# A change to a kernel

A Trainium2 kernel in Tile for eight cores. Each change is traced through the code before it is run; then its result is given, and at the end why.

## The inputs

From the reference program:

~~~python
kernel_name = 'mk_adaln_d1_jaxref_r8_0be8da'
~~~

The reference program's inputs, by name, type and shape, before any split over the cores:

~~~text
L0_attn_x: bfloat16 [8, 512, 128]
L0_attn_pre_norm_w: bfloat16 [128]
L0_attn_conv_w: bfloat16 [128, 1, 4]
L0_attn_conv_b: bfloat16 [128]
L0_attn_w_a: bfloat16 [128, 128]
L0_attn_w_i: bfloat16 [128, 128]
L0_attn_w_v: bfloat16 [128, 128]
L0_attn_out_proj_w: bfloat16 [128, 128]
L0_attn_decay_bias: bfloat16 [128]
L0_attn_ffn_norm_w: bfloat16 [128]
L0_attn_w_gate_up: bfloat16 [1024, 128]
L0_attn_w_down: bfloat16 [128, 512]
L0_ffn_gamma: bfloat16 [128]
L0_ffn_beta: bfloat16 [128]
L0_ffn_Wr: bfloat16 [128, 8]
L0_ffn_br: bfloat16 [8]
L0_ffn_W1: bfloat16 [8, 128, 512]
L0_ffn_b1: bfloat16 [8, 512]
L0_ffn_W2: bfloat16 [8, 512, 128]
L0_ffn_b2: bfloat16 [8, 128]
L0_c: bfloat16 [8, 128]
L0_wmod: bfloat16 [128, 768]
~~~

## The kernel

This version passes the check below.

~~~python
from contextlib import ExitStack
from concourse import mybir
from concourse.masks import make_identity
F32 = mybir.dt.float32
BF = mybir.dt.bfloat16
ALU = mybir.AluOpType
ACT = mybir.ActivationFunctionType
AX = mybir.AxisListType
ET = mybir.EngineType
ALL = ("core_a", "core_b", "hbm")
LNEXP = "natural_log_exp_and_others"
def input_shard_spec():
    return {"L0_attn_x": (ALL, None, None), "L0_c": (ALL, None)}
def kernel(tc, ins, outs):
    nc = tc.nc
    pe, act, dve, pool, sp = nc.tensor, nc.scalar, nc.vector, nc.gpsimd, nc.sync
    out = outs[0]
    g = lambda k: ins[k][(slice(None),) * len(ins[k].shape)]
    with ExitStack() as es:
        sb = es.enter_context(tc.sbuf_pool(name="sb", bufs=1))
        ps = es.enter_context(tc.psum_pool(name="ps", bufs=1))
        def S(shape, dt, name):
            return sb.tile(shape, dt, name=name)
        def bank(tag, bufs, shape=(128, 512), dt=F32):
            return ps.tile(list(shape), dt, name=tag, tag=tag, bufs=bufs)
        W = lambda: bank("w", 4)
        TR = lambda: bank("tr", 1, (128, 512), BF)
        HV = lambda t_, h: t_[:, 256 * h:256 * h + 256]
        es.enter_context(tc.manual_schedule(engines={ET.PE, ET.Activation, ET.DVE, ET.Pool, ET.SP}))
        def load(t_, src):
            sp.dma_start(out=t_, in_=src)
        def col(k):
            t_ = S([128, 1], BF, "c_" + k)
            src = g(k)
            load(t_[:], src.rearrange("a d -> d a") if len(src.shape) == 2 else src.rearrange("(d a) -> d a", a=1))
            return t_
        x_sb = S([128, 2, 2, 128], BF, "x_sb")
        xv = g("L0_attn_x")[0].rearrange("(h p j) d -> p h j d", p=128, j=2)
        load(x_sb[:, 0], xv[:, 0])
        cT = col("L0_c")
        wmod = S([128, 768], BF, "wmod")
        load(wmod[:, 0:256], g("L0_wmod")[:, 0:256])
        load(x_sb[:, 1], xv[:, 1])
        wq = S([128, 3, 128], BF, "wq")
        for i, k in enumerate(["L0_attn_w_v", "L0_attn_w_a", "L0_attn_w_i"]):
            load(wq[:, i, :], g(k))
        cw = S([128, 4], BF, "cw")
        load(cw[:], g("L0_attn_conv_w").rearrange("d a k -> d (a k)"))
        pnw = col("L0_attn_pre_norm_w")
        load(wmod[:, 256:768], g("L0_wmod")[:, 256:768])
        cvb = col("L0_attn_conv_b")
        dcb = col("L0_attn_decay_bias")
        wo = S([128, 128], BF, "wo")
        load(wo[:], g("L0_attn_out_proj_w"))
        wgu = S([128, 2, 4, 128], BF, "wgu")
        load(wgu[:], g("L0_attn_w_gate_up").rearrange("(h p c) d -> p h c d", h=2, c=4))
        fnw = col("L0_attn_ffn_norm_w")
        wd = S([128, 128, 4], BF, "wd")
        load(wd[:], g("L0_attn_w_down").rearrange("d (p c) -> d p c", c=4))
        w1 = S([128, 8, 128, 4], BF, "w1")
        w2 = S([128, 8, 4, 128], BF, "w2")
        b1 = S([128, 8, 4], BF, "b1")
        load(w2[:, 0:4], g("L0_ffn_W2")[0:4].rearrange("e (p c) h -> p e c h", c=4))
        load(b1[:], g("L0_ffn_b1").rearrange("e (p c) -> p e c", c=4))
        load(w2[:, 4:8], g("L0_ffn_W2")[4:8].rearrange("e (p c) h -> p e c h", c=4))
        b2 = S([8, 128], BF, "b2")
        load(b2[:], g("L0_ffn_b2"))
        load(w1[:, 0:4], g("L0_ffn_W1")[0:4].rearrange("e d (p c) -> d e p c", c=4))
        gam = col("L0_ffn_gamma")
        bet = col("L0_ffn_beta")
        wr = S([128, 8], BF, "wr")
        load(wr[:], g("L0_ffn_Wr"))
        br = S([1, 8], BF, "br")
        load(br[:], g("L0_ffn_br").rearrange("(a e) -> a e", a=1))
        load(w1[:, 4:8], g("L0_ffn_W1")[4:8].rearrange("e d (p c) -> d e p c", c=4))
        act.preload_act_table_set(LNEXP)
        om = S([128, 128], BF, "om")
        dve.memset(om[:], 1.0 / 128)
        junk = S([128, 256], BF, "junk")
        dve.memset(junk[:], 0.0)
        ident = S([128, 128], BF, "ident")
        make_identity(nc, ident[:])
        identf = S([128, 128], F32, "identf")
        pool.tensor_copy(identf[:], ident[:])
        eln = S([128, 1], F32, "eln")
        dve.memset(eln[:], 1e-5)
        erm = S([128, 1], F32, "erm")
        dve.memset(erm[:], 1e-6)
        hnT = S([128, 515], BF, "hnT")
        dve.memset(hnT[:, 0:3], 0.0)
        ones1 = S([1, 128], BF, "ones1")
        dve.memset(ones1[:], 1.0)
        ones8 = S([8, 8], F32, "ones8")
        dve.memset(ones8[:], 1.0)
        onesc = S([128, 256], F32, "onesc")
        pool.memset(onesc[:], 1.0)
        RBf = S([128, 8 * 33], BF, "RBf")
        pool.memset(RBf[:], 0.0)
        RB = RBf[:, 0:256].rearrange("p (e c q) -> p e c q", e=8, c=4)
        def warm(n, cols=256):
            t_ = bank("jk", 1)
            for _ in range(n):
                pe.matmul(t_[:, 0:cols], om[:], junk[:, 0:cols], start=True, stop=True)
        warm(13)
        xs = lambda h, j: x_sb[:, h, j, :]
        mv = S([128, 2, 2, 2], F32, "mv")
        st = S([128, 2, 2, 6], F32, "st")
        lnv = S([128, 2, 2], F32, "lnv")
        rs = S([128, 2, 2], F32, "rs")
        z = S([128, 2, 2, 128], F32, "z")
        ce_ = S([128, 1], F32, "ce_")
        sc_ = S([128, 1], BF, "sc_")
        mod = S([128, 6], F32, "mod")
        sa, ca, ga, sb_, cb, gb = [mod[:, i:i + 1] for i in range(6)]
        def stats(h):
            for j in range(2):
                dve.bn_stats(st[:, h, j, :], xs(h, j))
            for j in range(2):
                dve.bn_aggr(mv[:, h, j, :], st[:, h, j, :])
        def rstd(h):
            act.activation(lnv[:, h], mv[:, h, :, 1], ACT.Ln, bias=eln[:])
            act.activation(rs[:, h], lnv[:, h], ACT.Exp, scale=-0.5)
        hT = S([128, 512], F32, "hT")
        hb = S([128, 512], BF, "hb")
        sq = S([128, 512], BF, "sq")
        lnr = S([128, 512], F32, "lnr")
        R = S([128, 512], F32, "R")
        tj = lambda ap: ap.rearrange("d (p j) -> d j p", j=2)
        zps = [None, None]
        def znorm(h):
            for j in range(2):
                dve.tensor_scalar(z[:, h, j], xs(h, j), mv[:, h, j, 0:1], rs[:, h, j:j + 1], op0=ALU.subtract, op1=ALU.mult)
        def ztr(h):
            zps[h] = W()
            for j in range(2):
                pe.transpose(zps[h][:, j * 128:(j + 1) * 128], z[:, h, j], identf[:])
        def hmod(h):
            dve.tensor_scalar(tj(HV(hT, h)), zps[h][:, 0:256].rearrange("d (j p) -> d j p", j=2), ca, sa, op0=ALU.mult, op1=ALU.add)
        def rms(h, src, dst, eps, lnt, Rt):
            mp_ = W()
            pe.matmul(mp_[:, 0:256], om[:], HV(dst, h), start=True, stop=True)
            act.activation(HV(lnt, h), mp_[:, 0:256], ACT.Ln, bias=eps[:])
            act.activation(HV(Rt, h), HV(lnt, h), ACT.Exp, scale=-0.5)
        stats(0)
        act.activation(ce_[:], cT[:], ACT.Exp, scale=-1.0)
        rstd(0)
        dve.tensor_scalar(ce_[:], ce_[:], 1.0, None, op0=ALU.add)
        dve.reciprocal(ce_[:], ce_[:])
        dve.tensor_tensor(sc_[:], ce_[:], cT[:], op=ALU.mult)
        mp = W()
        mpb = bank("xo", 2)
        def modcol(i, o):
            one = i in (1, 4)
            pe.matmul(o, wmod[:, 128 * i:128 * i + 128], sc_[:], start=True, stop=not one)
            if one:
                pe.matmul(o, ones1[:], ones1[:, 0:1], start=False, stop=True)
        for i in range(2):
            modcol(i, mp[:, i:i + 1])
        znorm(0)
        ztr(0)
        dve.tensor_copy(mod[:, 0:2], mp[:, 0:2])
        for j in range(2):
            dve.bn_stats(st[:, 1, j, :], xs(1, j))
        for j in range(2):
            dve.bn_aggr(mv[:, 1, j, :], st[:, 1, j, :])
        rstd(1)
        hmod(0)
        act.activation(HV(sq, 0), HV(hT, 0), ACT.Square)
        wqp = TR()
        for j in range(3):
            pe.transpose(wqp[:, j * 128:(j + 1) * 128], wq[:, j, :], ident[:])
        wqT = S([128, 3, 128], BF, "wqT")
        act.copy(wqT[:].rearrange("p a b -> p (a b)"), wqp[:, 0:384])
        warm(4)
        znorm(1)
        rms(0, None, sq, erm, lnr, R)
        warm(1)
        ztr(1)
        warm(1)
        for i in range(2, 6):
            modcol(i, mpb[:, i:i + 1])
        scw = S([128, 4], F32, "scw")
        dve.tensor_tensor(scw[:], cw[:], pnw[:].to_broadcast([128, 4]), op=ALU.mult)
        wk = S([128, 4, 3, 128], BF, "wk")
        def taps(k):
            dve.tensor_scalar(wk[:, k].rearrange("p a b -> p (a b)"), wqT[:].rearrange("p a b -> p (a b)"), scw[:, k:k + 1], None, op0=ALU.mult)
        taps(0)
        hmod(1)
        act.activation(HV(sq, 1), HV(hT, 1), ACT.Square)
        taps(1)
        dve.tensor_tensor(hnT[:, 3:259], HV(hT, 0), HV(R, 0), op=ALU.mult)
        taps(2)
        taps(3)
        dve.tensor_copy(mod[:, 2:6], mpb[:, 2:6])
        bias = S([128, 3], F32, "bias")
        warm(3)
        bp = W()
        for j in range(3):
            pe.matmul(bp[:, j:j + 1], wqT[:, j, :], cvb[:], start=True, stop=True)
        rms(1, None, sq, erm, lnr, R)
        sgn = S([128, 2], F32, "sgn")
        m2 = mod[:, 2:6:3]
        pool.tensor_scalar(sgn[:], m2, 0.0, 2.0, op0=ALU.is_ge, op1=ALU.mult)
        pool.tensor_scalar(sgn[:], sgn[:], -1.0, None, op0=ALU.add)
        pool.tensor_tensor(m2, m2, sgn[:], op=ALU.mult)
        pool.tensor_scalar(m2, m2, 0.25, None, op0=ALU.max)
        pool.tensor_tensor(m2, m2, sgn[:], op=ALU.mult)
        gbc = S([128, 128], BF, "gbc")
        pool.tensor_copy(gbc[:], gb.to_broadcast([128, 128]))
        sgc = S([128, 1], BF, "sgc")
        pool.tensor_tensor(sgc[:], gb, sb_, op=ALU.mult)
        gc = S([128, 1], F32, "gc")
        pool.tensor_tensor(gc[:], gb, cb, op=ALU.mult)
        sbc = S([128, 1], BF, "sbc")
        pool.tensor_copy(sbc[:], sb_)
        Cm = S([128, 128], BF, "Cm")
        pool.tensor_tensor(Cm[:], ident[:], om[:], op=ALU.subtract)
        dga = S([128, 128], BF, "dga")
        pool.tensor_scalar(dga[:], ident[:], ga, None, op0=ALU.mult)
        for h in range(2):
            pool.tensor_copy(HV(hb, h), HV(hT, h))
        dve.tensor_copy(bias[:], bp[:, 0:3])
        dve.tensor_tensor(bias[:, 1:2], bias[:, 1:2], dcb[:], op=ALU.add)
        a = S([128, 512], F32, "a")
        ig = S([128, 512], F32, "ig")
        vb = S([128, 512], F32, "vb")
        iv = S([128, 512], F32, "iv")
        a2 = S([128, 512], F32, "a2")
        def gate(h, j, q):
            for k in range(4):
                pe.matmul(q[:, 0:256], wk[:, k, j, :], hnT[:, k + 256 * h:k + 256 * h + 256], start=(k == 0), stop=(k == 3))
            return q
        qa0 = gate(0, 1, W())
        qi0 = gate(0, 2, W())
        qv0 = gate(0, 0, bank("tr", 1))
        dve.tensor_tensor(hnT[:, 259:515], HV(hT, 1), HV(R, 1), op=ALU.mult)
        dve.tensor_scalar(HV(vb, 0), qv0[:, 0:256], bias[:, 0:1], None, op0=ALU.add)
        qa1 = gate(1, 1, W())
        qi1 = gate(1, 2, W())
        qv1 = gate(1, 0, bank("tr", 1))
        gp = bank("xo", 2)
        pe.matmul(gp[:, 0:128], gbc[:], ident[:], start=True, stop=True)
        pe.matmul(gp[0:1, 128:256], sgc[:], ident[:], start=True, stop=True)
        pe.matmul(gp[:, 256:257], Cm[:], sbc[:], start=True, stop=True)
        wop = bank("xo", 2)
        pe.matmul(wop[:, 0:128], wo[:], ident[:], start=True, stop=True)
        pe.matmul(wop[:, 128:256], wo[:], dga[:], start=True, stop=True)
        gbb = S([128, 128], BF, "gbb")
        sgb = S([1, 128], BF, "sgb")
        csb = S([128, 1], F32, "csb")
        woT = S([128, 2, 128], BF, "woT")
        act.activation(HV(a, 0), qa0[:, 0:256], ACT.Sigmoid, bias=bias[:, 1:2])
        act.activation(HV(a, 1), qa1[:, 0:256], ACT.Sigmoid, bias=bias[:, 1:2])
        act.activation(HV(ig, 0), qi0[:, 0:256], ACT.Sigmoid, bias=bias[:, 2:3])
        act.activation(HV(ig, 1), qi1[:, 0:256], ACT.Sigmoid, bias=bias[:, 2:3])
        act.preload_act_table_set("sqrt_and_others")
        ac = S([128, 512], F32, "ac")
        cd = S([128, 512], F32, "cd")
        w = S([128, 512], F32, "w_")
        s_ = S([128, 512], F32, "s_")
        rec = S([128, 512], BF, "rec")
        def decay(h):
            dve.tensor_scalar(HV(ac, h), HV(a, h), 1e-10, None, op0=ALU.max)
            for n in range(4):
                c0 = 256 * h + 64 * n
                dve.tensor_tensor_scan(cd[:, c0:c0 + 64], ac[:, c0:c0 + 64], onesc[:, 0:64], 1e10, op0=ALU.mult, op1=ALU.mult)
        for h in range(2):
            pool.tensor_tensor(HV(a2, h), HV(a, h), HV(a, h), op=ALU.mult)
        dve.tensor_scalar(HV(vb, 1), qv1[:, 0:256], bias[:, 0:1], None, op0=ALU.add)
        decay(0)
        dve.tensor_copy(gbb[:], gp[:, 0:128])
        dve.tensor_copy(csb[:], gp[:, 256:257])
        decay(1)
        for h in range(2):
            pool.tensor_tensor(HV(iv, h), HV(vb, h), HV(ig, h), op=ALU.mult)
        wguT = S([128, 2, 4, 128], BF, "wguT")
        wdT = S([128, 4, 128], BF, "wdT")
        fnwf = S([128, 1], F32, "fnwf")
        gbe = S([128, 2], F32, "gbe")
        b1f = S([128, 8, 4], F32, "b1f")
        wgp = []
        for hf in range(2):
            p_ = ps.tile([128, 512], BF, name="xo", tag="xo", bufs=2)
            wgp.append(p_)
            for c in range(4):
                pe.transpose(p_[:, c * 128:(c + 1) * 128], wgu[:, hf, c, :], ident[:])
        wdp = bank("tr", 1)
        for c in range(4):
            pe.matmul(wdp[:, c * 128:(c + 1) * 128], wd[:, :, c], dga[:], start=True, stop=True)
        warm(12)
        for h in range(2):
            act.activation(HV(w, h), HV(a2, h), ACT.Sqrt, scale=-1.0, bias=1.0)
        act.preload_act_table_set(LNEXP)
        for h in range(2):
            dve.scalar_tensor_tensor(HV(cd, h), HV(cd, h), 1.0, HV(iv, h), op0=ALU.min, op1=ALU.mult)
            if h == 0:
                dve.tensor_copy(woT[:].rearrange("p a b -> p (a b)"), wop[:, 0:256])
                dve.tensor_copy(sgb[:], gp[0:1, 128:256])
            dve.scalar_tensor_tensor(HV(s_, h), HV(w, h), 1e-4, HV(cd, h), op0=ALU.max, op1=ALU.mult)
            if h == 0:
                dve.tensor_tensor_scan(HV(rec, 0), HV(ac, 0), HV(s_, 0), 0.0, op0=ALU.mult, op1=ALU.add)
        dve.tensor_tensor_scan(HV(rec, 1), HV(ac, 1), HV(s_, 1), rec[:, 255:256], op0=ALU.mult, op1=ALU.add)
        pool.tensor_copy(gbe[:, 0:1], gam[:])
        pool.tensor_copy(gbe[:, 1:2], bet[:])
        pool.tensor_copy(b1f[:], b1[:])
        pool.tensor_copy(fnwf[:], fnw[:])
        Mcb = S([128, 128], BF, "Mcb")
        pool.tensor_scalar(RBf[:].rearrange("p (e k) -> p e k", k=33)[:, :, 0:32:8], b1[:], 0.0, None, op0=ALU.max)
        w2g = S([128, 8, 4, 128], BF, "w2g")
        for e in range(8):
            pool.tensor_tensor(w2g[:, e], w2[:, e], gbb[:].unsqueeze(1).to_broadcast([128, 4, 128]), op=ALU.mult)
        sq2 = S([128, 512], BF, "sq2")
        lnr2 = S([128, 512], F32, "lnr2")
        R2 = S([128, 512], F32, "R2")
        hn2T = S([128, 512], BF, "hn2T")
        x1s, xos = [], []
        for h in range(2):
            x1 = W()
            x1s.append(x1)
            pe.matmul(x1[:, 0:256], ident[:], HV(hb, h), start=True, stop=False)
            pe.matmul(x1[:, 0:256], woT[:, 0], HV(rec, h), start=False, stop=True)
            act.activation(HV(sq2, h), x1[:, 0:256], ACT.Square)
            warm(3)
            dve.tensor_scalar(wguT[:, h].rearrange("p a b -> p (a b)"), wgp[h][:], fnwf[:], None, op0=ALU.mult)
            rms(h, None, sq2, erm, lnr2, R2)
            warm(3)
            dve.tensor_tensor(HV(hn2T, h), x1[:, 0:256], HV(R2, h), op=ALU.mult)
        dgc = S([128, 128], BF, "dgc")
        dve.tensor_scalar(dgc[:], ident[:], gc[:], None, op0=ALU.mult)
        dve.tensor_scalar(Mcb[:], Cm[:], cb, None, op0=ALU.mult)
        dve.tensor_copy(wdT[:].rearrange("p a b -> p (a b)"), wdp[:])
        for h in range(2):
            xo = bank("xo", 2)
            xos.append(xo)
            pe.matmul(xo[:, 0:256], dga[:], HV(hb, h), start=True, stop=False)
            for j in range(2):
                pe.matmul(tj(xo[:, 0:256])[:, j, :], xs(h, j), ident[:], start=False, stop=False)
            pe.matmul(xo[:, 0:256], woT[:, 1], HV(rec, h), start=False, stop=False)
        act.preload_act_table_set("silu_and_others")
        av = S([128, 4, 512], BF, "av")
        xob = S([128, 512], BF, "xob")
        cp = bank("tr", 1)
        ces = [(e, c) for e in range(8) for c in range(4)]
        def cemm(n):
            for _ in range(n):
                e, c = ces.pop(0)
                pe.matmul(cp[0:8, 0:128], RB[:, e, c, :], w2g[:, e, c, :], start=(e + c == 0), stop=(e == 7 and c == 3))
        sq3 = S([128, 512], BF, "sq3")
        lnr3 = S([128, 512], F32, "lnr3")
        R3 = S([128, 512], F32, "R3")
        zb = S([128, 512], BF, "zb")
        sq4 = S([128, 512], BF, "sq4")
        lnr4 = S([128, 512], F32, "lnr4")
        R4 = S([128, 512], F32, "R4")
        xh = S([128, 512], BF, "xh")
        xnT = S([128, 512], BF, "xnT")
        hc, hd, m3, m4 = [None, None], [None, None], [None, None], [None, None]
        def b2_hc(h):
            hc[h] = W()
            pe.matmul(hc[h][:, 0:256], Cm[:], HV(xob, h), start=True, stop=True)
        def b2_sq3(h):
            act.activation(HV(sq3, h), hc[h][:, 0:256], ACT.Square)
            m3[h] = W()
            pe.matmul(m3[h][:, 0:256], om[:], HV(sq3, h), start=True, stop=True)
        def b2_ln3(h):
            act.activation(HV(lnr3, h), m3[h][:, 0:256], ACT.Ln, bias=eln[:])
        def b2_exp3(h):
            act.activation(HV(R3, h), HV(lnr3, h), ACT.Exp, scale=-0.5)
            dve.tensor_tensor(HV(zb, h), hc[h][:, 0:256], HV(R3, h), op=ALU.mult)
            hd[h] = W()
            pe.matmul(hd[h][:, 0:256], Mcb[:], HV(zb, h), start=True, stop=True)
        def b2_sq4(h):
            act.activation(HV(sq4, h), hd[h][:, 0:256], ACT.Square, bias=csb[:])
            m4[h] = W()
            pe.matmul(m4[h][:, 0:256], om[:], HV(sq4, h), start=True, stop=True)
        def b2_ln4(h):
            act.activation(HV(lnr4, h), m4[h][:, 0:256], ACT.Ln, bias=eln[:])
        def b2_exp4(h):
            act.activation(HV(R4, h), HV(lnr4, h), ACT.Exp, scale=-0.5)
            dve.scalar_tensor_tensor(HV(xh, h), hd[h][:, 0:256], csb[:], HV(R4, h), op0=ALU.add, op1=ALU.mult)
            dve.tensor_scalar(HV(xnT, h), HV(xh, h), gbe[:, 0:1], gbe[:, 1:2], op0=ALU.mult, op1=ALU.add)
        for h in range(2):
            for c in range(4):
                gp = W()
                pe.matmul(gp[:, 0:256], wguT[:, 0, c, :], HV(hn2T, h), start=True, stop=True)
                pe.matmul(gp[:, 256:512], wguT[:, 1, c, :], HV(hn2T, h), start=True, stop=True)
                sl = sb.tile([128, 256], F32, name="sl", tag="sl", bufs=3)
                act.activation(sl[:], gp[:, 0:256], ACT.Silu)
                dve.tensor_tensor(HV(av[:, c], h), sl[:], gp[:, 256:512], op=ALU.mult)
                if h == 1 and c == 2:
                    for c_ in range(4):
                        pe.matmul(xos[0][:, 0:256], wdT[:, c_, :], HV(av[:, c_], 0), start=False, stop=(c_ == 3))
                if h == 1 and c == 2:
                    act.copy(HV(xob, 0), xos[0][:, 0:256])
                    b2_hc(0)
        b2_sq3(0)
        act.preload_act_table_set(LNEXP)
        for c in range(4):
            pe.matmul(xos[1][:, 0:256], wdT[:, c, :], HV(av[:, c], 1), start=False, stop=(c == 3))
        warm(2)
        tk = lambda ap, h, j: tj(HV(ap, h))[:, j, :]
        cemm(4)
        b2_ln3(0)
        act.copy(HV(xob, 1), xos[1][:, 0:256])
        b2_hc(1)
        cemm(4)
        b2_exp3(0)
        b2_sq3(1)
        cemm(6)
        b2_sq4(0)
        b2_ln3(1)
        cemm(4)
        b2_ln4(0)
        b2_exp3(1)
        cemm(14)
        b2_exp4(0)
        ce = S([8, 128], F32, "ce")
        cb2 = S([8, 128], F32, "cb2")
        dd = S([8, 128], BF, "dd")
        dve.tensor_copy(ce[:], cp[0:8, 0:128])
        dve.tensor_tensor(cb2[:], b2[:], gbb[0:8, :], op=ALU.mult)
        dve.tensor_tensor(cb2[:], ce[:], cb2[:], op=ALU.add)
        tp = bank("tr", 1)
        pe.matmul(tp[0:8, 0:128], ones8[:], cb2[:], start=True, stop=True)
        dve.tensor_tensor(dd[:], tp[0:8, 0:128], ce[:], op=ALU.subtract)
        lg = S([128, 4, 8], F32, "lg")
        t8 = S([128, 4, 8], F32, "t8")
        G = S([128, 4, 8], F32, "G")
        mk = S([128, 4, 8], F32, "mk")
        sm = S([128, 4], F32, "sm")
        GT = S([8, 512], BF, "GT")
        bc = lambda ap: ap.to_broadcast([128, 2, 8])
        def router_logits(h):
            lp = bank("tr", 1)
            for j in range(2):
                pe.matmul(lp[:, j * 8:j * 8 + 8], tk(xnT, h, j), wr[:], start=True, stop=False)
                pe.matmul(lp[:, j * 8:j * 8 + 8], ones1[:], br[:], start=False, stop=True)
            s2 = slice(2 * h, 2 * h + 2)
            dve.tensor_copy(lg[:, s2].rearrange("p a b -> p (a b)"), lp[:, 0:16])
            for j in range(2):
                dve.max(t8[:, 2 * h + j], lg[:, 2 * h + j])
            dve.tensor_tensor(mk[:, s2], lg[:, s2], bc(t8[:, s2, 1:2]), op=ALU.is_ge)
            dve.tensor_tensor(lg[:, s2], lg[:, s2], bc(t8[:, s2, 0:1]), op=ALU.subtract)
        def router_exp(h):
            s2 = slice(2 * h, 2 * h + 2)
            act.activation(G[:, s2], lg[:, s2], ACT.Exp)
        def router_gates(h):
            s2 = slice(2 * h, 2 * h + 2)
            dve.reduce_sum(sm[:, s2], G[:, s2], axis=AX.X)
            dve.reciprocal(sm[:, s2], sm[:, s2])
            dve.tensor_tensor(G[:, s2], G[:, s2], mk[:, s2], op=ALU.mult)
            dve.tensor_tensor(G[:, s2], G[:, s2], bc(sm[:, s2].unsqueeze(2)), op=ALU.mult)
        h1s = {}
        osb = S([128, 4, 128], BF, "osb")
        acc = S([128, 4, 128], F32, "acc")
        def cols(hs):
            return (0, 512) if len(hs) == 2 else (256 * hs[0], 256 * hs[0] + 256)
        def up_(e, hs, on_dve=(2,), before=None):
            lo, hi = cols(hs)
            h1 = sb.tile([128, 4, 512], BF, name="h1", tag="h1", bufs=4)
            for c in range(4):
                q = W()
                pe.matmul(q[:, 0:hi - lo], w1[:, e, :, c], xnT[:, lo:hi], start=True, stop=True)
                if before is not None and before(c) is not None:
                    before(c)(1)
                if c in on_dve:
                    dve.tensor_scalar(h1[:, c, lo:hi], q[:, 0:hi - lo], b1f[:, e, c:c + 1], 0.0, op0=ALU.add, op1=ALU.max)
                else:
                    act.activation(h1[:, c, lo:hi], q[:, 0:hi - lo], ACT.Relu, bias=b1f[:, e, c:c + 1])
            h1s[e, hs] = h1
        def down(e, hs):
            h1 = h1s.pop((e, hs))
            y = bank("xo", 2)
            for h in hs:
                for j in range(2):
                    t = 2 * h + j
                    for c in range(4):
                        pe.matmul(y[:, t * 128:(t + 1) * 128], tk(h1[:, c], h, j), w2g[:, e, c, :],
                                  start=(c == 0), stop=(c == 3))
            return y
        def gating(e, hs, y):
            for h in hs:
                for j in range(2):
                    t = 2 * h + j
                    dve.scalar_tensor_tensor((osb if e == 7 else acc)[:, t], y[:, t * 128:(t + 1) * 128], G[:, t, e:e + 1],
                                             acc[:, t], op0=ALU.mult, op1=ALU.add)
        def gtr(h):
            gtp = bank("tr", 1)
            for j in range(2):
                pe.transpose(gtp[0:8, j * 128:(j + 1) * 128], G[:, 2 * h + j, :], identf[:])
            act.copy(HV(GT, h), gtp[0:8, 0:256])
        def base(h):
            bs = bank("jk", 1)
            for j in range(2):
                t = 2 * h + j
                o = bs[:, j * 128:(j + 1) * 128]
                pe.matmul(o, tk(xob, h, j), ident[:], start=True, stop=False)
                pe.matmul(o, tk(zb, h, j), dgc[:], start=False, stop=False)
                pe.matmul(o, ones1[:], sgb[:], start=False, stop=False)
                pe.matmul(o, GT[:, t * 128:(t + 1) * 128], dd[:], start=False, stop=True)
            act.copy(acc[:, 2 * h:2 * h + 2].rearrange("p a b -> p (a b)"), bs[:, 0:256])
        H0, H1, HB = (0,), (1,), (0, 1)
        b2_sq4(1)
        router_logits(0)
        up_(0, H0, (), lambda c: (None, None, b2_ln4, b2_exp4)[c])
        router_exp(0)
        up_(1, H0, (2,))
        router_gates(0)
        gtr(0)
        router_logits(1)
        up_(0, H1, ())
        router_exp(1)
        base(0)
        router_gates(1)
        y = down(0, H0)
        gating(0, H0, y)
        up_(1, H1)
        y = down(1, H0)
        gating(1, H0, y)
        gtr(1)
        base(1)
        y = down(0, H1)
        gating(0, H1, y)
        units = [(1, H1), (2, HB), (3, HB), (4, HB), (5, HB), (6, H0), (7, H0), (6, H1), (7, H1)]
        every = S([128, 2, 8, 256], BF, "every")
        for i, (e, hs) in enumerate(units):
            if i + 1 < len(units):
                up_(*units[i + 1])
            y = down(e, hs)
            gating(e, hs, y)
        with tc.collective(replica_groups=[list(range(8))], shared_outs=[every[:, 0], every[:, 1]], sems=2) as cc:
            for h in range(2):
                mine = osb[:, 2 * h:2 * h + 2].rearrange("p a b -> p (a b)")
                inc = cc.remote_dma_broadcast_einops(every[:, h], mine, remote_sem=cc.sems[h], repeat="R p f -> S p R f")
                cc.wait_inc(cc.sems[h], inc, acquire=[every[:, h]])
        for h in range(2):
            for r_ in range(0, 8, 4):
                sp.dma_start(out=out[r_:r_ + 4].rearrange("b (h p j) d -> p b h j d", h=2, j=2)[:, :, h],
                             in_=every[:, h, r_:r_ + 4, :].rearrange("p b (j d) -> p b j d", j=2))
~~~

## The check

Each version is built for the chip and then run in the instruction-level simulator with its race detector on. The run must end, and the outputs must be finite and agree with the reference within bounds. A version can fail by a data race, a semaphore race, a deadlock, NaN or inf, wrong values, a read of memory that it has not written, or a refusal by the build. The simulator fills memory that was never written with NaN and refuses most reads of bytes that still belong to an earlier tile. Tile gives a tile its slot at its first write; tiles of one tag take their slots in the order in which the code first writes them, while other ready work may be reordered; a deadlock over slots is found when the kernel is built.

## Change 1, to the kernel above

~~~diff
--- before.py
+++ after.py
@@ -186,18 +186,22 @@
             dve.tensor_scalar(wk[:, k].rearrange("p a b -> p (a b)"), wqT[:].rearrange("p a b -> p (a b)"), scw[:, k:k + 1], None, op0=ALU.mult)
         taps(0)
         hmod(1)
+        dve.tensor_copy(mod[:, 2:6], mpb[:, 2:6])
         act.activation(HV(sq, 1), HV(hT, 1), ACT.Square)
         taps(1)
         dve.tensor_tensor(hnT[:, 3:259], HV(hT, 0), HV(R, 0), op=ALU.mult)
         taps(2)
         taps(3)
-        dve.tensor_copy(mod[:, 2:6], mpb[:, 2:6])
         bias = S([128, 3], F32, "bias")
         warm(3)
         bp = W()
         for j in range(3):
             pe.matmul(bp[:, j:j + 1], wqT[:, j, :], cvb[:], start=True, stop=True)
         rms(1, None, sq, erm, lnr, R)
+        Cm = S([128, 128], BF, "Cm")
+        pool.tensor_tensor(Cm[:], ident[:], om[:], op=ALU.subtract)
+        for h in range(2):
+            pool.tensor_copy(HV(hb, h), HV(hT, h))
         sgn = S([128, 2], F32, "sgn")
         m2 = mod[:, 2:6:3]
         pool.tensor_scalar(sgn[:], m2, 0.0, 2.0, op0=ALU.is_ge, op1=ALU.mult)
@@ -206,21 +210,21 @@
         pool.tensor_scalar(m2, m2, 0.25, None, op0=ALU.max)
         pool.tensor_tensor(m2, m2, sgn[:], op=ALU.mult)
         gbc = S([128, 128], BF, "gbc")
-        pool.tensor_copy(gbc[:], gb.to_broadcast([128, 128]))
         sgc = S([128, 1], BF, "sgc")
         pool.tensor_tensor(sgc[:], gb, sb_, op=ALU.mult)
         gc = S([128, 1], F32, "gc")
         pool.tensor_tensor(gc[:], gb, cb, op=ALU.mult)
         sbc = S([128, 1], BF, "sbc")
         pool.tensor_copy(sbc[:], sb_)
-        Cm = S([128, 128], BF, "Cm")
-        pool.tensor_tensor(Cm[:], ident[:], om[:], op=ALU.subtract)
+        fnwf = S([128, 1], F32, "fnwf")
+        pool.tensor_copy(fnwf[:], fnw[:])
+        gbe = S([128, 2], F32, "gbe")
+        b1f = S([128, 8, 4], F32, "b1f")
         dga = S([128, 128], BF, "dga")
-        pool.tensor_scalar(dga[:], ident[:], ga, None, op0=ALU.mult)
-        for h in range(2):
-            pool.tensor_copy(HV(hb, h), HV(hT, h))
         dve.tensor_copy(bias[:], bp[:, 0:3])
         dve.tensor_tensor(bias[:, 1:2], bias[:, 1:2], dcb[:], op=ALU.add)
+        dve.tensor_scalar(dga[:], ident[:], ga, None, op0=ALU.mult)
+        dve.tensor_copy(gbc[:], gb.to_broadcast([128, 128]))
         a = S([128, 512], F32, "a")
         ig = S([128, 512], F32, "ig")
         vb = S([128, 512], F32, "vb")
@@ -235,9 +239,6 @@
         qv0 = gate(0, 0, bank("tr", 1))
         dve.tensor_tensor(hnT[:, 259:515], HV(hT, 1), HV(R, 1), op=ALU.mult)
         dve.tensor_scalar(HV(vb, 0), qv0[:, 0:256], bias[:, 0:1], None, op0=ALU.add)
-        qa1 = gate(1, 1, W())
-        qi1 = gate(1, 2, W())
-        qv1 = gate(1, 0, bank("tr", 1))
         gp = bank("xo", 2)
         pe.matmul(gp[:, 0:128], gbc[:], ident[:], start=True, stop=True)
         pe.matmul(gp[0:1, 128:256], sgc[:], ident[:], start=True, stop=True)
@@ -245,10 +246,15 @@
         wop = bank("xo", 2)
         pe.matmul(wop[:, 0:128], wo[:], ident[:], start=True, stop=True)
         pe.matmul(wop[:, 128:256], wo[:], dga[:], start=True, stop=True)
+        qa1 = gate(1, 1, W())
+        qi1 = gate(1, 2, W())
+        qv1 = gate(1, 0, bank("tr", 1))
         gbb = S([128, 128], BF, "gbb")
         sgb = S([1, 128], BF, "sgb")
         csb = S([128, 1], F32, "csb")
         woT = S([128, 2, 128], BF, "woT")
+        dve.tensor_copy(gbb[:], gp[:, 0:128])
+        dve.tensor_copy(woT[:].rearrange("p a b -> p (a b)"), wop[:, 0:256])
         act.activation(HV(a, 0), qa0[:, 0:256], ACT.Sigmoid, bias=bias[:, 1:2])
         act.activation(HV(a, 1), qa1[:, 0:256], ACT.Sigmoid, bias=bias[:, 1:2])
         act.activation(HV(ig, 0), qi0[:, 0:256], ACT.Sigmoid, bias=bias[:, 2:3])
@@ -266,18 +272,15 @@
                 dve.tensor_tensor_scan(cd[:, c0:c0 + 64], ac[:, c0:c0 + 64], onesc[:, 0:64], 1e10, op0=ALU.mult, op1=ALU.mult)
         for h in range(2):
             pool.tensor_tensor(HV(a2, h), HV(a, h), HV(a, h), op=ALU.mult)
+        decay(0)
         dve.tensor_scalar(HV(vb, 1), qv1[:, 0:256], bias[:, 0:1], None, op0=ALU.add)
-        decay(0)
-        dve.tensor_copy(gbb[:], gp[:, 0:128])
         dve.tensor_copy(csb[:], gp[:, 256:257])
+        dve.tensor_copy(sgb[:], gp[0:1, 128:256])
         decay(1)
         for h in range(2):
             pool.tensor_tensor(HV(iv, h), HV(vb, h), HV(ig, h), op=ALU.mult)
         wguT = S([128, 2, 4, 128], BF, "wguT")
         wdT = S([128, 4, 128], BF, "wdT")
-        fnwf = S([128, 1], F32, "fnwf")
-        gbe = S([128, 2], F32, "gbe")
-        b1f = S([128, 8, 4], F32, "b1f")
         wgp = []
         for hf in range(2):
             p_ = ps.tile([128, 512], BF, name="xo", tag="xo", bufs=2)
@@ -287,15 +290,12 @@
         wdp = bank("tr", 1)
         for c in range(4):
             pe.matmul(wdp[:, c * 128:(c + 1) * 128], wd[:, :, c], dga[:], start=True, stop=True)
-        warm(12)
+        warm(10)
         for h in range(2):
             act.activation(HV(w, h), HV(a2, h), ACT.Sqrt, scale=-1.0, bias=1.0)
         act.preload_act_table_set(LNEXP)
         for h in range(2):
             dve.scalar_tensor_tensor(HV(cd, h), HV(cd, h), 1.0, HV(iv, h), op0=ALU.min, op1=ALU.mult)
-            if h == 0:
-                dve.tensor_copy(woT[:].rearrange("p a b -> p (a b)"), wop[:, 0:256])
-                dve.tensor_copy(sgb[:], gp[0:1, 128:256])
             dve.scalar_tensor_tensor(HV(s_, h), HV(w, h), 1e-4, HV(cd, h), op0=ALU.max, op1=ALU.mult)
             if h == 0:
                 dve.tensor_tensor_scan(HV(rec, 0), HV(ac, 0), HV(s_, 0), 0.0, op0=ALU.mult, op1=ALU.add)
@@ -303,7 +303,6 @@
         pool.tensor_copy(gbe[:, 0:1], gam[:])
         pool.tensor_copy(gbe[:, 1:2], bet[:])
         pool.tensor_copy(b1f[:], b1[:])
-        pool.tensor_copy(fnwf[:], fnw[:])
         Mcb = S([128, 128], BF, "Mcb")
         pool.tensor_scalar(RBf[:].rearrange("p (e k) -> p e k", k=33)[:, :, 0:32:8], b1[:], 0.0, None, op0=ALU.max)
         w2g = S([128, 8, 4, 128], BF, "w2g")
@@ -320,10 +319,10 @@
             pe.matmul(x1[:, 0:256], ident[:], HV(hb, h), start=True, stop=False)
             pe.matmul(x1[:, 0:256], woT[:, 0], HV(rec, h), start=False, stop=True)
             act.activation(HV(sq2, h), x1[:, 0:256], ACT.Square)
-            warm(3)
+            warm(2)
             dve.tensor_scalar(wguT[:, h].rearrange("p a b -> p (a b)"), wgp[h][:], fnwf[:], None, op0=ALU.mult)
             rms(h, None, sq2, erm, lnr2, R2)
-            warm(3)
+            warm(4)
             dve.tensor_tensor(HV(hn2T, h), x1[:, 0:256], HV(R2, h), op=ALU.mult)
         dgc = S([128, 128], BF, "dgc")
         dve.tensor_scalar(dgc[:], ident[:], gc[:], None, op0=ALU.mult)
@@ -384,15 +383,16 @@
                 gp = W()
                 pe.matmul(gp[:, 0:256], wguT[:, 0, c, :], HV(hn2T, h), start=True, stop=True)
                 pe.matmul(gp[:, 256:512], wguT[:, 1, c, :], HV(hn2T, h), start=True, stop=True)
+                if h == 1 and c == 3:
+                    act.copy(HV(xob, 0), xos[0][:, 0:256])
                 sl = sb.tile([128, 256], F32, name="sl", tag="sl", bufs=3)
                 act.activation(sl[:], gp[:, 0:256], ACT.Silu)
                 dve.tensor_tensor(HV(av[:, c], h), sl[:], gp[:, 256:512], op=ALU.mult)
                 if h == 1 and c == 2:
                     for c_ in range(4):
                         pe.matmul(xos[0][:, 0:256], wdT[:, c_, :], HV(av[:, c_], 0), start=False, stop=(c_ == 3))
-                if h == 1 and c == 2:
-                    act.copy(HV(xob, 0), xos[0][:, 0:256])
-                    b2_hc(0)
+                warm(1)
+        b2_hc(0)
         b2_sq3(0)
         act.preload_act_table_set(LNEXP)
         for c in range(4):
@@ -403,26 +403,23 @@
         b2_ln3(0)
         act.copy(HV(xob, 1), xos[1][:, 0:256])
         b2_hc(1)
-        cemm(4)
+        cemm(5)
         b2_exp3(0)
         b2_sq3(1)
-        cemm(6)
+        cemm(8)
         b2_sq4(0)
         b2_ln3(1)
-        cemm(4)
+        cemm(5)
         b2_ln4(0)
         b2_exp3(1)
-        cemm(14)
+        cemm(10)
+        warm(3)
         b2_exp4(0)
+        b2_sq4(1)
+        warm(3)
         ce = S([8, 128], F32, "ce")
         cb2 = S([8, 128], F32, "cb2")
         dd = S([8, 128], BF, "dd")
-        dve.tensor_copy(ce[:], cp[0:8, 0:128])
-        dve.tensor_tensor(cb2[:], b2[:], gbb[0:8, :], op=ALU.mult)
-        dve.tensor_tensor(cb2[:], ce[:], cb2[:], op=ALU.add)
-        tp = bank("tr", 1)
-        pe.matmul(tp[0:8, 0:128], ones8[:], cb2[:], start=True, stop=True)
-        dve.tensor_tensor(dd[:], tp[0:8, 0:128], ce[:], op=ALU.subtract)
         lg = S([128, 4, 8], F32, "lg")
         t8 = S([128, 4, 8], F32, "t8")
         G = S([128, 4, 8], F32, "G")
@@ -484,39 +481,44 @@
                     t = 2 * h + j
                     dve.scalar_tensor_tensor((osb if e == 7 else acc)[:, t], y[:, t * 128:(t + 1) * 128], G[:, t, e:e + 1],
                                              acc[:, t], op0=ALU.mult, op1=ALU.add)
+        bss = [None, None]
         def gtr(h):
-            gtp = bank("tr", 1)
-            for j in range(2):
-                pe.transpose(gtp[0:8, j * 128:(j + 1) * 128], G[:, 2 * h + j, :], identf[:])
-            act.copy(HV(GT, h), gtp[0:8, 0:256])
+            bss[h] = bank("jk", 1)
+            for j in range(2):
+                pe.transpose(bss[h][0:8, 256 + j * 128:384 + j * 128], G[:, 2 * h + j, :], identf[:])
+            act.copy(HV(GT, h), bss[h][0:8, 256:512])
         def base(h):
-            bs = bank("jk", 1)
             for j in range(2):
                 t = 2 * h + j
-                o = bs[:, j * 128:(j + 1) * 128]
+                o = bss[h][:, j * 128:(j + 1) * 128]
                 pe.matmul(o, tk(xob, h, j), ident[:], start=True, stop=False)
                 pe.matmul(o, tk(zb, h, j), dgc[:], start=False, stop=False)
                 pe.matmul(o, ones1[:], sgb[:], start=False, stop=False)
                 pe.matmul(o, GT[:, t * 128:(t + 1) * 128], dd[:], start=False, stop=True)
-            act.copy(acc[:, 2 * h:2 * h + 2].rearrange("p a b -> p (a b)"), bs[:, 0:256])
+            act.copy(acc[:, 2 * h:2 * h + 2].rearrange("p a b -> p (a b)"), bss[h][:, 0:256])
         H0, H1, HB = (0,), (1,), (0, 1)
-        b2_sq4(1)
         router_logits(0)
-        up_(0, H0, (), lambda c: (None, None, b2_ln4, b2_exp4)[c])
+        up_(0, H0, (), lambda c: (None, b2_ln4, b2_exp4, None)[c])
         router_exp(0)
+        dve.tensor_copy(ce[:], cp[0:8, 0:128])
+        dve.tensor_tensor(cb2[:], b2[:], gbb[0:8, :], op=ALU.mult)
+        dve.tensor_tensor(cb2[:], ce[:], cb2[:], op=ALU.add)
+        tp = bank("jk", 1)
+        pe.matmul(tp[0:8, 0:128], ones8[:], cb2[:], start=True, stop=True)
+        dve.tensor_tensor(dd[:], tp[0:8, 0:128], ce[:], op=ALU.subtract)
         up_(1, H0, (2,))
         router_gates(0)
         gtr(0)
         router_logits(1)
+        base(0)
+        y = down(0, H0)
         up_(0, H1, ())
         router_exp(1)
-        base(0)
+        gating(0, H0, y)
+        y = down(1, H0)
         router_gates(1)
-        y = down(0, H0)
-        gating(0, H0, y)
+        gating(1, H0, y)
         up_(1, H1)
-        y = down(1, H0)
-        gating(1, H0, y)
         gtr(1)
         base(1)
         y = down(0, H1)
~~~

### Trace

1. The hunks in order.
 - `mod[:, 2:6]` is copied from `mpb` (tag xo) earlier on DVE.
 - `Cm` and the `hb` copies move up on Pool; `fnwf` joins them. `dga` and `gbc` move from Pool to DVE.
 - PE issues `gp` and `wop` (xo) before `qa1`, `qi1`, `qv1` (w, w, tr). `gbb` and `woT` are copied earlier; `sgb` follows `csb`.
 - `decay(0)` precedes the `vb` copy of half 1.
 - Several `warm` counts change (tag jk, one slot).
 - The copy to `xob` half 0 moves to h=1, c=3; `b2_hc(0)` follows the loop. A `warm(1)` joins each loop trip.
 - The `cemm` counts become 4, 5, 8, 5, 10. `b2_sq4(1)` moves up.
 - The block `ce`, `cb2`, `tp`, `dd` moves behind `router_logits(0)`, `up_(0, H0, ...)` and `router_exp(0)`; `tp` goes from tr to jk.
 - `gtr` and `base` share one jk tile `bss[h]`. The calls of `down`, `gating` and `base` are reordered.

2. Early `mod` copy. Its source is `mpb` columns 2 to 5, written by `modcol` for i = 2..5 before the `taps` in the text. The clamp on `m2` (columns 2 and 5) is still behind it. Does `dga` on DVE read `ga` before Pool has clamped it? `dve.tensor_scalar(dga[:], ident[:], ga, ...)` comes after the last `pool.tensor_tensor(m2, m2, sgn[:], ...)` in the text, so Tile's dependency covers column 2; `gbc` is likewise behind the clamp of column 5. Both are SBUF operands, legal for DVE. `hb` still reads `hT` after both `hmod` calls. `fnw` is loaded by DMA into its own tile before `fnwf` reads it. These close.

3. Reordered `gp` and `wop`. Can PE stand at `gp` for ever? It needs `gbc` (DVE, after `bias`, which needs `bp`), `sgc`, `Cm` and `sbc` (Pool). `bp` is earlier on PE, and Pool does not need `qa1`. DVE then does the second half of `hnT`, `vb` half 0 from `qv0`, and `gbb` from `gp`; every producer is earlier on PE. `mpb`, `gp`, `wop` take xo slots 0, 1, 0, and `mpb` was read long before. `wgp[0]` needs `wop` free: `woT` reads it on DVE before anything that needs `wgp`. `wgp[1]` needs `gp` free: `gbb`, `csb`, `sgb` all read it on DVE, also earlier. In tr, `qv1` follows `qv0`, and `wdp` follows `vb` half 1. `decay(0)` needs only `a` half 0 from ACT. No cycle here.

4. The `b2` steps. `cemm` total: 4+5+8+5+10 = 32, equal to `len(ces)` = 8 x 4, so (7,3) still gets the stop. `xob` half 0 reads `xos[0]`, finished after c=2 of h=1; the copy is at c=3, and `b2_hc(0)` follows it. Tag w has four slots: after `b2_exp4(0)` frees `hd[0]` and `m4[0]`, `hd[1]` and `m4[1]` stay live, leaving two for `q` of `up_`. At c=1 `b2_ln4(1)` frees `m4[1]`; at c=2 `b2_exp4(1)` comes on DVE. The `q` tiles of c=0 and c=1 are freed by ACT. This closes, given that the instructions reach it.

5. The tag tr, one slot. Its tiles in write order near the end are `wdp`, then `cp = bank("tr", 1)` first written by `cemm(4)`, then the next `bank("tr", 1)`. In the version before, the order was `dve.tensor_copy(ce[:], cp[0:8, 0:128])`, then `tp` in tr, `dd`, then `lp` in `router_logits(0)`. Now `tp` is in jk, so the successor of `cp` is `lp` of `router_logits(0)`. Is every read of `cp` issued before `lp` is wanted?

6. The changed text by engine, from `router_logits(0)`.
 - PE: `pe.matmul(lp[:, 0:8], tk(xnT, 0, 0), wr[:], ...)` is the first write of `lp`. It takes the only tr slot, so it waits for the release of `cp`.
 - The release of `cp` needs all its accessors: 32 `cemm` matmuls, earlier on PE, and the one reader `dve.tensor_copy(ce[:], cp[0:8, 0:128])`.
 - DVE: `dve.tensor_copy(lg[:, s2]..., lp[:, 0:16])`, then two `dve.max`, `mk`, `lg`, then the DVE part of `b2_exp4(1)`, and only then the copy to `ce`.
 The `lg` copy waits for the `lp` matmuls; they wait for the `ce` copy; that copy is behind the `lg` copy on DVE.

7. Could DVE issue the `ce` copy first, since its inputs are ready? The line `es.enter_context(tc.manual_schedule(engines={ET.PE, ET.Activation, ET.DVE, ET.Pool, ET.SP}))` names DVE and PE, so both follow the written order. The Trainium skill's PSUM page says that VectorE queues are strict FIFO and that matmuls keep program order, so the chip does not reorder them either. Another slot for `lp`? `bank("tr", 1)` gives bufs=1, and 4+1+1+2 = 8 banks are all in use. The cycle stands: `lp` write -> `ce` copy -> `lg` copy -> `lp` write.

8. The rest of the tail. `tp` in jk follows the `warm` tiles, which have no readers. `bss[0]` follows `tp` once `dd` has read it; `bss[1]` follows `bss[0]` after `base(0)`'s copy into `acc`. In `bss[h]` the transposes fill columns 256 to 511 (128 x 2, fp32, end of the 2 KiB bank) and `base` fills 0 to 255. A start=True in `base` clears bits in that bank, as the Trainium skill's PSUM page states, but not the data of the transposes; each accumulation there runs to its end before the next begins. `GT` is copied out and read back from SBUF. `down(0, H0)` and `down(1, H0)` take the two xo slots, and `gating` for the first precedes the third `y`. `h1` has four slots and at most two are live. No further fault.

9. Weighing. The order cycle over the single tr slot does not depend on timing: it holds on any schedule that keeps the written order of PE and DVE. Slot assignment happens in the build, so the forecast is that the build finds a deadlock between `cp` and `lp`, before any value or race could be examined. The residual doubt is whether `manual_schedule` leaves DVE freedom to lift the ready `ce` copy ahead.

Verdict before the run: it deadlocks (chance of passing: 5 in 100).

### Result

The version deadlocked.

~~~text
concourse.bass_interp.DeadlockException: Deadlock detected!
Tile tr_663 (needed by I-664, InstMatmult from kernel.py::433) is waiting for a slot of tag 'tr' (without tag= or offset=, a tile's tag is its name) of pool 'ps' (bufs=1); all of that tag's slots are held by tr_494.
If the tiles on a line above must be live at the same time, raise bufs= for their tag or give some of them another tag.
Core 0, ins I-665, InstMatmult from kernel.py::434 deadlocked waiting for instruction I-664, InstMatmult from kernel.py::433 to start in instruction I-665
Core 0, ins I-666, InstMatmult from kernel.py::433 deadlocked waiting for instruction I-665, InstMatmult from kernel.py::434 to start in instruction I-666
Core 0, ins I-667, InstMatmult from kernel.py::434 deadlocked waiting for instruction I-666, InstMatmult from kernel.py::433 to start in instruction I-667
Core 0, ins I-667, InstMatmult from kernel.py::434 deadlocked waiting for instruction I-665, InstMatmult from kernel.py::434 to start in instruction I-667
Core 0, ins I-668, InstTensorCopy from kernel.py::436 deadlocked waiting for instruction I-665, InstMatmult from kernel.py::434 to complete in instruction I-668
Core 0, ins I-668, InstTensorCopy from kernel.py::436 deadlocked waiting for instruction I-667, InstMatmult from kernel.py::434 to complete in instruction I-668
Core 0, ins I-669, InstMax from kernel.py::438 deadlocked waiting for instruction I-668, InstTensorCopy from kernel.py::436 to complete in instruction I-669
Core 0, ins I-670, InstMax from kernel.py::438 deadlocked waiting for instruction I-668, InstTensorCopy from kernel.py::436 to complete in instruction I-670
Core 0, ins I-670, InstMax from kernel.py::438 deadlocked waiting for instruction I-669, InstMax from kernel.py::438 to start in instruction I-670
Core 0, ins I-671, InstTensorTensor from kernel.py::439 deadlocked waiting for instruction I-670, InstMax from kernels/t
~~~

## Trying a fix

Steps 6 and 7 found this cycle. In the message, tr_663, needed by I-664, is `lp` of `router_logits(0)`; tr_494, holding the one slot, is `cp`; the waiting InstTensorCopy I-668 is the `lg` copy, ahead of the `ce` copy on DVE.

~~~diff
--- before.py
+++ after.py
@@ -421,4 +421,5 @@
         cb2 = S([8, 128], F32, "cb2")
         dd = S([8, 128], BF, "dd")
+        dve.tensor_copy(ce[:], cp[0:8, 0:128])
         lg = S([128, 4, 8], F32, "lg")
         t8 = S([128, 4, 8], F32, "t8")
@@ -501,5 +502,4 @@
         up_(0, H0, (), lambda c: (None, b2_ln4, b2_exp4, None)[c])
         router_exp(0)
-        dve.tensor_copy(ce[:], cp[0:8, 0:128])
         dve.tensor_tensor(cb2[:], b2[:], gbb[0:8, :], op=ALU.mult)
         dve.tensor_tensor(cb2[:], ce[:], cb2[:], op=ALU.add)
~~~

The `ce` copy now stands before `router_logits(0)` on DVE and needs only the 32 `cemm` matmuls, earlier on PE, so `cp` is released before `lp` is written. The rest of the block stays moved, `tp` stays in jk, and no tile or bank is added. The jk chain `tp`, `bss[0]`, `bss[1]` and the xo chain of `down` close by count. The risk is a second fault in that tail, which the deadlock hid from the simulator. Chance of passing: 90 in 100.

The patched version passed the check.

The run confirms that the build orders every instruction and that the outputs agree; the patched version was not run on a chip. The patch cures the fault for the check. It gives up one part of the change: the `ce` copy again precedes `router_logits(0)` on DVE, while the rest of the block stays moved. By the code, the same line between `cemm(10)` and `b2_exp4(0)` would also break the cycle, provided that `ce = S([8, 128], F32, "ce")`, which now stands lower, moves up ahead of it; no run tested that.

## Why change 1 failed

The rule is in the message: a tile waits while its tag's slots are held. A slot is released only after the last use of its tile, so that use must not stand, on an engine that keeps the written order, behind work that needs a tile waiting for that slot. Here the last use is the read by the `ce` copy. `manual_schedule` keeps that order on DVE.

Before the change, the `ce` copy and `dd` both stood ahead of `router_logits(0)`, so tr passed from `cp` to `tp` to `lp`, each tile read before the next was wanted.

On a chip. The build stops while the instructions are being ordered, so no program exists and nothing reaches a chip.

The trace in hindsight. Steps 5 to 7 decided it. The result settles the doubt left in step 9, whether DVE might lift the `ce` copy ahead: it was not lifted.

Recounted: 4+5+8+5+10 = 32 equals `len(ces)`; 4+1+1+2 = 8 banks; 128 x 2 columns from 256 end at 511.

Step 4 is false in one detail: `b2_exp4(0)` does not free `m4[0]`. The last reader of `m4[0]` is the Ln in `b2_ln4(0)`, which is written earlier; `b2_exp4(0)` frees only `hd[0]`. The slot count after it is the same, so the step's conclusion is not affected.

Step 4 rested on the condition "given that the instructions reach it". The patched version meets it, and its pass agrees with the conclusions of steps 4 and 8.

To carry over. When a change moves the last use of a tile in a one-slot tag under `manual_schedule`, find the next tile of that tag. Check that the moved use still precedes, on its own engine, everything that waits for that next tile, and that nothing the moved use itself waits for needs that tile.
